# A change to a kernel

A Trainium2 kernel in raw Bass. Each change is traced through the code before it is run; then its result is given, and at the end why.

## The inputs

From the reference program:

~~~python
kernel_name = 'mk_audio_tower_d1_tok_audfeat1024_r4_b118d9'
~~~

The reference program's inputs, by name, type and shape:

~~~text
x: float32 [64, 80, 125]
L0_tok_W: float32 [640, 256]
L0_tok_b: float32 [256]
L0_tok_gamma: float32 [256]
L0_tok_beta: float32 [256]
L0_attn_w_q: float32 [256, 256]
L0_attn_w_k: float32 [256, 256]
L0_attn_w_v: float32 [256, 256]
L0_attn_w_o: float32 [256, 256]
L0_ffn_gate_w: float32 [8, 256]
L0_ffn_gate_b: float32 [8]
L0_ffn_w1: float32 [8, 256, 1024]
L0_ffn_b1: float32 [8, 1024]
L0_ffn_w2: float32 [8, 1024, 256]
L0_ffn_b2: float32 [8, 256]
~~~

## The kernel

This version passes the check below. Parts that the changes do not touch are left out, as marked.

~~~python
from contextlib import ExitStack, contextmanager
import numpy as np
import concourse.bass as bass
from concourse import mybir
B, MELS, FRAMES = 64, 80, 125
PF, HOP, NP = 8, 4, 30
D, NH, HD = 256, 16, 16
E, FF = 8, 1024
P = 128
PADN = 32
BPT = P // PADN
TILES = B // BPT
KC = D // P
HC = FF // P
G, GH = 4, 4
GD = GH * HD
SLOT_TILES = B * NP * 2 // P + E - 1
BEYOND = 4096
EPS = 1e-5
MAGIC = 1.5 * 2.0 ** 23
C_IDENT, C_MEAN, C_SAME, C_REP, C_TRI, C_ONES = (P * i for i in range(6))
C_SLOTMASK = 6 * P
C_BMASK = C_SLOTMASK + GH
C_DMASK = C_BMASK + BPT
# ... lines 25 to 31 left out
def constants():
# ... lines 33 to 44 left out
    c[:, C_DMASK:C_DMASK + PADN] = p[:, None] % PADN == np.arange(PADN)
    c[:, C_VALID] = valid
    c[:, C_DOWN:C_DOWN + E] = E - np.arange(E)
    c[:, C_TILE:C_TILE + SLOT_TILES] = np.arange(SLOT_TILES)
    c[:, C_HMASK:C_HMASK + GD] = p[:, None] // PADN == np.arange(GD) // HD
    c[:, C_TOKEN:C_TOKEN + 2 * TILES] = np.tile(np.arange(TILES) * BPT, 2) + p[:, None] // PADN
# ... lines 51 to 56 stand in the diff
    def add(self, ins):
        ins.then_inc(self.sem, 1)
        self.n += 1
    def wait(self):
        self.eng.wait_ge(self.sem, self.base + self.n)
    def __call__(self, ins):
        self.add(ins)
        self.wait()
    @contextmanager
    def loop(self, start, end, steps):
        before = self.base + self.n
        with self.eng.Fori(start, end) as i:
            self.base, self.n = before + (i - start) * steps, 0
            yield i
            assert self.n == steps, (self.n, steps)
        self.base, self.n = before + (end - start) * steps, 0
def build(nc, xp, wt, rows, attn_w, gate_w, gate_b, w1, b1, w2, b2, const_in, out):
    f32, bf16, i32, u32 = mybir.dt.float32, mybir.dt.bfloat16, mybir.dt.int32, mybir.dt.uint32
    ALU, ACT, AX = mybir.AluOpType, mybir.ActivationFunctionType, mybir.AxisListType
    xs = nc.dram_tensor("normed_rows", (TILES * P, D), f32).ap()
    out_rows = out.rearrange("b n d -> (b n) d")
    ctx = ExitStack()
    with ctx:
        def sb(name, shape, dt=f32):
            return ctx.enter_context(nc.sbuf_tensor(name, shape, dt))
        def sem(name):
            return ctx.enter_context(nc.semaphore(name))
        W1 = sb("W1", [P, E, KC, FF])
        W2 = sb("W2", [P, E, HC, D])
        H = sb("H", [P, TILES, D])
        X = sb("X", [P, TILES, D])
        CO = sb("CO", [P, C_ALL])
        IDB = sb("IDB", [P, P], bf16)
        W2flat = W2[:, :, :, :].rearrange("p e h d -> p (e h d)")
        at = [0]
        def carve(shape, dt=f32):
            n = int(np.prod(shape))
            words = n if dt == f32 else n // 2
            ap = W2flat[:, at[0]:at[0] + words]
            at[0] += words
            if dt != f32:
                ap = ap.bitcast(dt)
            names = "abcde"[:len(shape)]
# ... lines 100 to 106 stand in the diff
        TV = carve([KC, D], bf16)
        QS = [carve([G, P], bf16) for _ in range(2)]
        KH = carve([G, P], bf16)
        KL = carve([G, P], bf16)
        KXH = [carve([G, GH, P], bf16) for _ in range(2)]
        KXL = [carve([G, GH, P], bf16) for _ in range(2)]
        S = carve([G * GH, PADN])
        PR = carve([G * GH, PADN])
# ... lines 115 to 121 stand in the diff
        MX = carve([G * GH])
        RS = carve([G * GH])
        XQR = carve([KC, BPT, GH, PADN], bf16)
# ... lines 125 to 136 stand in the diff
        B1 = sb("B1", [P, E * HC])
        B2 = sb("B2", [P, E, D])
        R = sb("R", [P, 10, TILES, E])
        GATE = sb("GATE", [P, 2, TILES])
        SLOT = sb("SLOT", [P, 2, TILES])
        SLOTT = sb("SLOTT", [P, 2, TILES])
# ... lines 143 to 157 left out
        HP = QI[:, :, :].rearrange("p t d -> p (t d)").bitcast(f32).rearrange("p (u h) -> p u h", u=2)
        HT = sb("HT", [P, HC, P])
        Y = sb("Y", [P, 2, D])
        PS = [ctx.enter_context(nc.psum_tensor(f"PS{i}", [P, 512], f32)) for i in range(8)]
        psT = PS[0][:, 0:KC * P].rearrange("p (k n) -> p k n", k=KC)
        psQ, psK = (PS[i][:, :].rearrange("p (g n) -> p g n", g=G) for i in (1, 2))
# ... lines 164 to 170 stand in the diff
        s_embed_w_in = sem("embed_w_in")
        s_attn_w_in = sem("attn_w_in")
        s_misc_in = sem("misc_in")
        s_w1_in = sem("w1_in")
        s_w2_in = sem("w2_in")
        s_idb = sem("idb")
        s_abs_sums = sem("abs_sums")
# ... lines 178 to 185 stand in the diff
        s_scale_rep = sem("scale_rep")
        s_scales_read = sem("scales_read")
        s_quantised = sem("quantised")
        s_q_turned = sem("q_turned")
        s_qT = sem("qT")
# ... lines 191 to 204 left out
        s_pT = sem("pT")
        s_mixed = sem("mixed")
# ... lines 207 to 218 stand in the diff
        s_ranked = sem("ranked")
        s_experts_known = sem("experts_known")
# ... lines 221 to 228 left out
        s_rows_out = sem("rows_out")
# ... lines 230 to 238 left out
        s_pool_waits = sem("pool_waits")
        s_cleared = sem("cleared")
# ... lines 241 to 248 stand in the diff
                eng.wait_ge(semaphore, n)
        def const(a, n):
            return CO[:, a:a + n]
        block = ctx.enter_context(nc.Block())
        @block.sync
        def _(eng):
# ... lines 255 to 271 stand in the diff
            for e in range(E // 2, E):
                eng.dma_start(W2[:, e, :, :], w2[e].rearrange("(h p) d -> p h d", p=P)).then_inc(s_w2_in, 16)
        @block.tensor
# ... lines 275 to 310 stand in the diff
                for m, ps, done in ((0, psQ, s_q_made), (1, psK, s_k_made)):
                    if m:
                        free(pe, s_k_low, t)
                    for g in range(G):
                        for k in range(KC):
                            last = mm(ps[:, g, :], TQK[:, k, m, g, :, :], XQR[:, k, :, 0, :], start=k == 0, stop=k == KC - 1)
# ... lines 317 to 348 left out
            def attention(t, u, first=False, ahead=2):
                if ahead >= 1:
                    project(t + 1)
                if ahead >= 2:
                    turn_tile(t + 2)
# ... lines 354 to 360 stand in the diff
            project(0)
            turn_tile(1)
            attention(0, 0, first=True)
            attention(1, 1)
            with pe.Fori(1, TILES // 2 - 1) as i:
                for u in range(2):
                    attention(2 * i + u, u)
# ... lines 368 to 401 stand in the diff
            mm(PS[2][:, 0:TILES * E], const(C_ONES, P), oh, start=True, stop=True).then_inc(s_ranked, 1)
            pe.wait_ge(s_row_hot, 1)
# ... lines 404 to 435 left out
            def output(t):
                e = expert(t)
                pe.wait_ge(s_hT, t + 1)
                free(pe, s_y_biased, t)
                for h in range(HC):
# ... lines 441 to 447 stand in the diff
            pe.wait_ge(s_w2_in, 16 * E)
            def experts(i):
# ... lines 450 to 466 left out
        def _(act):
            act.dma_start(AW, attn_w).then_inc(s_attn_w_in, 16)
# ... lines 469 to 485 stand in the diff
                for k in range(KC):
                    last = nc.scalar.activation(
                        XQR[:, k], psT[:, k, :].rearrange("p (b n) -> p b n", b=BPT).unsqueeze(2).to_broadcast([P, BPT, GH, PADN]),
                        ACT.Copy)
                last.then_inc(s_qT, 1)
            def split(t, u):
                act.wait_ge(s_q_made, t + 1)
                free(act, s_scored, t - 1)
                nc.scalar.activation(QS[u], psQ, ACT.Copy).then_inc(s_q_hi, 1)
                act.wait_ge(s_k_made, t + 1)
                free(act, s_k_spread_high, t)
                free(act, s_k_low, t)
                nc.scalar.activation(KH, psK, ACT.Copy).then_inc(s_k_hi, 1)
            def take_probs(t):
                act.wait_ge(s_p_turned, t + 1)
                free(act, s_mixed, t)
                nc.scalar.activation(PT, psPT, ACT.Copy).then_inc(s_pT, 1)
            def exps(t):
                act.wait_ge(s_s_centred, t + 1)
                free(act, s_p_turned, t)
                nc.scalar.activation(PR[:, :, 0:NP], S[:, :, 0:NP], ACT.Exp).then_inc(s_probs, 1)
# ... lines 507 to 517 left out
            act.wait_ge(s_cleared, 1)
            attention(0, 0, first=True)
            attention(1, 1)
            with act.Fori(1, TILES // 2 - 1) as i:
                for u in range(2):
                    attention(2 * i + u, u)
# ... lines 524 to 547 stand in the diff
                act.wait_ge(s_xg_turned, t + 1)
                free(act, s_hidden, t - 1)
                nc.scalar.activation(XGT[:, u, :, :], psT, ACT.Copy).then_inc(s_xgT, 1)
            def relu(t):
                e = act.value_load(EI[0:1, bass.ds(t, 1)], min_val=0, max_val=E - 1)
                act.wait_ge(s_h_turned, t + 1)
                free(act, s_y_made, t)
                for h in range(HC):
                    last = nc.scalar.activation(HT[:, h, :], PS[5 + h // 4][:, (h % 4) * P:(h % 4 + 1) * P], ACT.Relu,
                                                bias=B1[:, bass.ds(e * HC + h, 1)])
# ... lines 558 to 573 left out
        def _(pool):
# ... lines 575 to 581 left out
            def centre(t):
                pool.wait_ge(s_s_max, t + 1)
                pool.tensor_tensor(S[:, :, 0:NP], S[:, :, 0:NP], MX.unsqueeze(2).to_broadcast([P, G * GH, NP]),
                                   ALU.subtract).then_inc(s_s_centred, 1)
            def attention(t, u, ahead=1):
# ... lines 587 to 592 stand in the diff
            with pool.Fori(1, TILES // 2 - 1) as i:
                for u in range(2):
# ... lines 595 to 597 left out
            def gather(t, u):
                free(pool, s_xg_turned, t - 1)
                pool.sem_inc(s_pool_waits, 1)
                pool.tensor_copy(SIDX[:, 0, u:u + 1], TAKE[:, bass.ds(t, 1)]).then_inc(s_take_idx, 1)
                pool.wait_ge(s_take_idx, t + 1)
                pool.sem_inc(s_pool_waits, 1)
                pool.indirect_dma_start(XG[:, u, :], None, xs,
                                        bass.IndirectOffsetOnAxis(ap=SIDX[:, 0, u:u + 1], axis=0)).then_inc(s_xg_in[u], 16)
            def give(t, u):
                pool.tensor_copy(SIDX[:, 1, u:u + 1], GIVE[:, bass.ds(t, 1)]).then_inc(s_give_idx, 1)
                pool.wait_ge(s_give_idx, t + 1)
                pool.wait_ge(s_y_ready, t + 1)
                free(pool, s_y_added, 16 * t)
                pool.sem_inc(s_pool_waits, 1)
                pool.indirect_dma_start(out_rows, bass.IndirectOffsetOnAxis(ap=SIDX[:, 1, u:u + 1], axis=0), Y[:, u, :],
# ... lines 613 to 619 stand in the diff
            def experts(i):
                for u in range(2):
# ... lines 622 to 633 left out
        def _(dve):
            v = nc.vector
            step = Chain(dve, s_dve_step)
# ... lines 637 to 734 stand in the diff
                                   scale.to_broadcast([P, TILES, PADN]), ALU.mult, ALU.mult).then_inc(s_scales_read, 1)
            dve.wait_ge(s_scales_read, 1)
            def split(t, u):
                dve.wait_ge(s_q_hi, t + 1)
                v.tensor_tensor(QS[u][GD:P], psQ[GD:P], QS[u][GD:P], ALU.subtract).then_inc(s_q_split, 1)
                dve.wait_ge(s_k_hi, t + 1)
                free(dve, s_k_spread, t)
                v.tensor_tensor(KL, psK, KH, ALU.subtract).then_inc(s_k_low, 1)
                dve.wait_ge(s_k_low, t + 1)
                free(dve, s_scored, t - 1)
                for h in range(GH):
                    last = v.tensor_scalar(KXL[u][:, :, h, :], KL, CO[:, C_SLOTMASK + h:C_SLOTMASK + h + 1], None, ALU.mult)
                last.then_inc(s_k_spread, 1)
            def scale_scores(t):
                dve.wait_ge(s_scored, t + 1)
                free(dve, s_probs, t)
                v.tensor_tensor(S, psS[:, :].rearrange("p (h n) -> p h n", n=PADN),
                                SIG[:, bass.ds(t, 1), :].to_broadcast([P, G * GH, PADN]), ALU.mult).then_inc(s_s_scaled, 1)
                dve.wait_ge(s_s_scaled, t + 1)
                v.tensor_reduce(MX, S[:, :, 0:NP], AX.X, ALU.max).then_inc(s_s_max, 1)
# ... lines 755 to 781 left out
            step.wait()
            split(0, 0)
            spread_v(0, 0)
            attention(0, 0, first=True)
            attention(1, 1)
            with step.loop(1, TILES // 2 - 1, 2) as i:
                for u in range(2):
                    attention(2 * i + u, u)
# ... lines 790 to 810 stand in the diff
                return SM[:, i, :].unsqueeze(2).to_broadcast([P, TILES, E])
            down = const(C_DOWN, E).unsqueeze(1).to_broadcast([P, TILES, E])
            step(v.tensor_reduce(col(0), r(1), AX.X, ALU.max))
            v.tensor_tensor(r(2), r(1), wide(0), ALU.subtract).then_inc(s_logits_centred, 1)
            dve.wait_ge(s_logits_exp, 1)
            step(v.tensor_reduce(col(1), r(1), AX.X, ALU.add))
# ... lines 817 to 835 left out
            count = R[:, a, TILES - 1, :]
# ... lines 837 to 851 left out
            v.tensor_scalar(EI[:, :], EF[:, :], float(E - 1), None, ALU.min).then_inc(s_experts_known, 1)
# ... lines 853 to 861 left out
            step(v.tensor_scalar(SLOTT[:, :, :], SLOTT[:, :, :], MAGIC, -MAGIC, ALU.add, ALU.add))
            step(v.scalar_tensor_tensor(SLOT[:, :, :], SLOTT[:, :, :], -float(P), SLOT[:, :, :], ALU.mult, ALU.add))
            step.add(v.tensor_copy(FACT[:, 0:2], const(C_TOKEN, 4 * TILES).rearrange("p (f k t) -> p f k t", f=2, k=2)))
            step(v.tensor_copy(FACT[:, 2], GATE[:, :, :]))
# ... lines 866 to 872 stand in the diff
            hot = TILE1[:, 0].rearrange("p k t s -> p (k t) s")
            v.tensor_tensor(hot, flat(SLOTT[:, :, :]).to_broadcast(pairs),
                            const(C_TILE, SLOT_TILES).unsqueeze(1).to_broadcast(pairs), ALU.is_equal).then_inc(s_tile_hot, 1)
            rows = [P, 2 * TILES, P]
            v.tensor_tensor(ROW1.rearrange("p k t r -> p (k t) r"), flat(SLOT[:, :, :]).to_broadcast(rows),
                            const(C_ROW, P).unsqueeze(1).to_broadcast(rows), ALU.is_equal).then_inc(s_row_hot, 1)
# ... lines 879 to 898 left out
            def take_y(t, u, i):
# ... lines 900 to 902 left out
                v.tensor_tensor(Y[:, u, :], PS[7][:, 0:D], B2[:, e, :], ALU.add).then_inc(s_y_biased, 1)
                dve.wait_ge(s_y_biased, t + 1)
                v.tensor_scalar(Y[:, u, :], Y[:, u, :], SGATE[:, bass.ds(t, 1)], None, ALU.mult).then_inc(s_y_ready, 1)
# ... lines 906 to 918 left out
def kernel(x, L0_tok_W, L0_tok_b, L0_tok_gamma, L0_tok_beta, L0_attn_w_q, L0_attn_w_k, L0_attn_w_v, L0_attn_w_o,
# ... lines 920 to 928 left out
    xp = pixels.reshape(TILES, BPT, 5, P, PADN).transpose(0, 3, 2, 1, 4).reshape(TILES, P, 5, P)
# ... lines 930 to 951 left out
~~~

## The check

Each version is built for the chip and then run in the instruction-level simulator with its race detector on. The run must end, and the outputs must be finite and agree with the reference within bounds. A version can fail by a data race, a semaphore race, a deadlock, NaN or inf, wrong values, a read of memory that it has not written, or a refusal by the build. The simulator fills memory that was never written with NaN and refuses most reads of bytes that still belong to an earlier tile.

## Change 1, to the kernel above

~~~diff
--- before.py
+++ after.py
@@ -51,6 +51,18 @@
     c[:, C_TOKEN + 2 * TILES:C_ROW] = p[:, None] % PADN
     c[:, C_ROW:C_ROW + P] = p
     return c
+QT = 4
+XPB = 4
+BEFORE_ATTENTION = """a0 w0 b0 a1 w1 b1 c0 a2 d0 w2 e0 b2 c1 f0 a3 d1 w3 b3 e1 g0 c2 f1 h0 d2 g1 e2 c3 f2 h1 d3 g2 e3 f3
+    h2 g3 s0 h3""".split()
+AFTER_ATTENTION = """c0 c1 d0 c2 d1 e0 c3 d2 e1 f0 d3 e2 f1 g0 e3 f2 g1 h0 f3 g2 t0 h1 o0 g3 t1 h2 x0 o1 t2 h3 y0 x1 o2 t3 y1 x2
+    o3 y2 x3 y3""".split()
+def follow(order, steps):
+    for step in order:
+        if step[0] in steps:
+            steps[step[0]](int(step[1]))
+def tiles_of(q):
+    return range(QT * q, QT * (q + 1))
 class Chain:
     def __init__(self, eng, sem):
         self.eng, self.sem, self.base, self.n = eng, sem, 0, 0
@@ -100,7 +112,7 @@
             kw = dict(zip(names, shape))
             return ap if len(shape) == 1 else ap.rearrange(f"p ({' '.join(names)}) -> p {' '.join(names)}", **kw)
         WT = carve([5, D])
-        XP = [carve([5, P]) for _ in range(2)]
+        XP = [carve([5, P]) for _ in range(XPB)]
         ROWS = carve([3, D])
         AW = carve([4, KC * D])
         TQK = carve([KC, 2, G, 2, GD], bf16)
@@ -115,7 +127,7 @@
         PT = carve([G, P])
         VX = [W2flat[:, u * BPT * G * (GD + GH):(u + 1) * BPT * G * (GD + GH)].rearrange(
             "p (b g c) -> p b g c", b=BPT, g=G) for u in range(2)]
-        assert 2 * BPT * G * (GD + GH) <= 2 * 5 * D
+        assert 2 * BPT * G * (GD + GH) <= 5 * D + XPB * 5 * P
         SIG = carve([TILES, PADN])
         DV = carve([TILES, BPT])
         SREP = carve([TILES * BPT])
@@ -125,12 +137,11 @@
         assert at[0] <= E * HC * D
         QI = sb("QI", [P, TILES, D], bf16)
         TO = sb("TO", [P, KC, D], bf16)
-        XQT = sb("XQT", [P, KC, P], bf16)
-        XF = sb("XF", [P, D])
-        XT = sb("XT", [P, KC, P])
+        XQT = sb("XQT", [P, 2, KC, P], bf16)
+        XT = sb("XT", [P, 2, KC, P])
         ST = sb("ST", [P, TILES, 6])
         MV = sb("MV", [P, 2, TILES])
-        SM = sb("SM", [P, 10, TILES])
+        SM = sb("SM", [P, 11, TILES])
         AL = sb("AL", [P, 4, 4])
         GW = sb("GW", [P, KC, E])
         GB = sb("GB", [P, E])
@@ -164,7 +175,10 @@
         psV = [PS[3 + j // 2][:, (j % 2) * D:(j % 2 + 1) * D] for j in range(BPT)]
         psS = PS[5]
         psPT = PS[6][:, :].rearrange("p (g n) -> p g n", g=G)
-        psO = PS[7][:, 0:D]
+        psT2 = [PS[i][:, 0:KC * P].rearrange("p (k n) -> p k n", k=KC) for i in (0, 1)]
+        psO = [PS[7][:, 0:D], PS[2][:, 0:D]]
+        psM = [PS[3 + q][:, 0:QT] for q in range(TILES // QT)]
+        psL = PS[3]
         psA = PS[7][:, 0:G * (GD + GH)].rearrange("p (g c) -> p g c", g=G)
         psE = [PS[1][:, 0:D], PS[2][:, 0:D]]
         s_const_in = sem("const_in")
@@ -178,8 +192,6 @@
         s_abs_total = sem("abs_total")
         s_embedded = sem("embedded")
         s_biased = sem("biased")
-        s_sqrt_in = sem("sqrt_in")
-        s_sqrt_out = sem("sqrt_out")
         s_part_sums = sem("part_sums")
         s_batch_means = sem("batch_means")
         s_scale_diag = sem("scale_diag")
@@ -207,12 +219,8 @@
         s_attended = sem("attended")
         s_o_made = sem("o_made")
         s_h_new = sem("h_new")
-        s_x2_made = sem("x2_made")
-        s_x2_fixed = sem("x2_fixed")
-        s_x2_turned = sem("x2_turned")
         s_x2T = sem("x2T")
         s_logits_made = sem("logits_made")
-        s_logits_in = sem("logits_in")
         s_logits_centred = sem("logits_centred")
         s_logits_exp = sem("logits_exp")
         s_picks = sem("picks")
@@ -241,8 +249,19 @@
         s_k_spread_high = sem("k_spread_high")
         s_s_max = sem("s_max")
         s_dve_step = sem("dve_step")
-        s_act_step = sem("act_step")
-        s_xp_in = [sem(f"xp_in{u}") for u in range(2)]
+        s_xp_in = [sem(f"xp_in{u}") for u in range(XPB)]
+        KINDS = ("token", "row", "batch", "batch2", "row2")
+        s_var = {k: sem(f"var_{k}") for k in KINDS}
+        s_dev = {k: sem(f"dev_{k}") for k in KINDS}
+        s_factors = {k: sem(f"factors_{k}") for k in KINDS}
+        s_normed = {k: sem(f"normed_{k}") for k in KINDS}
+        s_tokens = sem("tokens")
+        s_gamma_done = sem("gamma_done")
+        s_to_int = sem("to_int")
+        s_to_int_done = sem("to_int_done")
+        s_o_turned = sem("o_turned")
+        s_oT = sem("oT")
+        s_x2_turned = sem("x2_turned")
         s_xg_in = [sem(f"xg_in{u}") for u in range(2)]
         def free(eng, semaphore, n):
             if not (isinstance(n, int) and n <= 0):
@@ -255,17 +274,23 @@
             eng.dma_start(CO[:, :], const_in).then_inc(s_const_in, 16)
             eng.dma_start(WT, wt).then_inc(s_embed_w_in, 16)
             eng.dma_start(ROWS, rows).then_inc(s_embed_w_in, 16)
-            for u in range(2):
+            for u in range(XPB):
                 eng.dma_start(XP[u], xp[u]).then_inc(s_xp_in[u], 16)
-            with eng.Fori(0, TILES // 2 - 1) as i:
-                for u in range(2):
-                    eng.wait_ge(s_embedded, 2 * i + u + 1)
-                    eng.dma_start(XP[u], xp[bass.ds(2 * i + u + 2, 1)].rearrange("o p c n -> (o p) c n")).then_inc(s_xp_in[u], 16)
+            with eng.Fori(0, TILES // XPB - 1) as i:
+                for u in range(XPB):
+                    t = XPB * i + u
+                    eng.wait_ge(s_embedded, t + 1)
+                    eng.dma_start(XP[u], xp[bass.ds(t + XPB, 1)].rearrange("o p c n -> (o p) c n")).then_inc(s_xp_in[u], 16)
+            for e in range(E):
+                eng.dma_start(W1[:, e, :, :], w1[e].rearrange("(k p) h -> p k h", p=P)).then_inc(s_w1_in, 16)
+            eng.dma_start(B2[:, :, :], b2).then_inc(s_w1_in, 16)
             eng.wait_ge(s_attended, TILES)
             for e in range(E // 2):
                 eng.dma_start(W2[:, e, :, :], w2[e].rearrange("(h p) d -> p h d", p=P)).then_inc(s_w2_in, 16)
-            eng.wait_ge(s_x2_made, TILES)
-            eng.dma_start(xs.rearrange("(t p) d -> p t d", p=P), X[:, :, :]).then_inc(s_rows_out, 16)
+            xs4 = xs.rearrange("(t p) d -> p t d", p=P)
+            for q in range(TILES // QT):
+                eng.wait_ge(s_normed["row2"], q + 1)
+                eng.dma_start(xs4[:, QT * q:QT * (q + 1), :], X[:, QT * q:QT * (q + 1), :]).then_inc(s_rows_out, 16)
             o4 = out.rearrange("(t j) n d -> j n t d", j=BPT)
             for j in range(BPT):
                 eng.dma_start(o4[j], H[PADN * j:PADN * j + NP, :, :]).then_inc(s_residual_out, 16)
@@ -275,36 +300,34 @@
         def _(pe):
             mm = nc.tensor.matmul
             pe.wait_ge(s_const_in, 16)
-            pe.wait_ge(s_abs_sums, 1)
-            mm(PS[0][:, 0:4], const(C_ONES, P), AL[:, 0, :], start=True, stop=True).then_inc(s_abs_total, 1)
             pe.wait_ge(s_embed_w_in, 32)
-            def embed(i, u, free):
-                pe.wait_ge(s_xp_in[u], 16 * (i + 1))
-                if free is not None:
-                    pe.wait_ge(s_biased, free)
-                for k in range(5):
-                    last = mm(psE[u], XP[u][:, k, :], WT[:, k, :], start=k == 0, stop=k == 4)
-                last.then_inc(s_embedded, 1)
-            for u in range(2):
-                embed(0, u, None)
-            with pe.Fori(1, TILES // 2) as i:
-                for u in range(2):
-                    embed(i, u, 2 * i + u - 1)
-            def batch_means(n):
-                for m in range(2):
-                    pe.wait_ge(s_part_sums, 2 * n + m + 1)
-                    mm(PS[0][:, 0:TILES], const(C_MEAN, P), SM[:, m, :], start=True, stop=True).then_inc(s_batch_means, 1)
-            batch_means(0)
+            def embed(q):
+                for t in tiles_of(q):
+                    pe.wait_ge(s_xp_in[t % XPB], 16 * (t // XPB + 1))
+                    free(pe, s_biased, t - 1)
+                    for k in range(5):
+                        last = mm(psE[t % 2], XP[t % XPB][:, k, :], WT[:, k, :], start=k == 0, stop=k == 4)
+                    last.then_inc(s_embedded, 1)
+            def weight_sums(q):
+                if q == 0:
+                    pe.wait_ge(s_abs_sums, 1)
+                    mm(PS[0][:, 0:4], const(C_ONES, P), AL[:, 0, :], start=True, stop=True).then_inc(s_abs_total, 1)
+            means = [0]
+            def batch_mean(q, row=0):
+                means[0] += 1
+                pe.wait_ge(s_part_sums, means[0])
+                mm(psM[q], const(C_MEAN, P), SM[:, row, QT * q:QT * (q + 1)], start=True, stop=True).then_inc(s_batch_means, 1)
+            follow(BEFORE_ATTENTION[:BEFORE_ATTENTION.index("s0")], {"a": embed, "w": weight_sums, "d": batch_mean})
             pe.wait_ge(s_scale_diag, 2)
             mm(PS[1][:, 0:TILES * BPT], const(C_REP, P), DV.rearrange("p t b -> p (t b)"), start=True, stop=True).then_inc(s_scale_rep, 1)
             mm(PS[2][:, :], const(C_SAME, P), SIG.rearrange("p t n -> p (t n)"), start=True, stop=True).then_inc(s_scale_rep, 1)
-            def turn(t):
+            def turn(t, ps):
                 for k in range(KC):
-                    last = mm(psT[:, k, :], QI[:, t, k * P:(k + 1) * P], IDB[:, :], start=True, stop=True)
+                    last = mm(ps[:, k, :], QI[:, t, k * P:(k + 1) * P], IDB[:, :], start=True, stop=True)
                 return last
             def turn_tile(t):
                 free(pe, s_qT, t)
-                turn(t).then_inc(s_q_turned, 1)
+                turn(t, psT).then_inc(s_q_turned, 1)
             def project(t):
                 pe.wait_ge(s_qT, t + 1)
                 free(pe, s_q_split, t)
@@ -354,7 +377,7 @@
                 score(t, u)
                 if not first:
                     mix(t - 1, 1 - u)
-            pe.wait_ge(s_quantised, 1)
+            pe.wait_ge(s_quantised, TILES // QT)
             pe.wait_ge(s_scales_read, 1)
             pe.wait_ge(s_idb, 1)
             turn_tile(0)
@@ -368,34 +391,40 @@
             attention(TILES - 2, 0, ahead=1)
             attention(TILES - 1, 1, ahead=0)
             mix(TILES - 1, 1)
-            batch_means(1)
-            pe.wait_ge(s_quantised, 2)
-            def project_out(t):
-                pe.wait_ge(s_qT, t + TILES)
-                turn(t).then_inc(s_q_turned, 1)
-                pe.wait_ge(s_qT, t + TILES + 1)
-                free(pe, s_h_new, t)
+            def turn_out(t):
+                free(pe, s_oT, t - 1)
+                turn(t, psT2[t % 2]).then_inc(s_o_turned, 1)
+            def project_out(q):
+                pe.wait_ge(s_quantised, TILES // QT + q + 1)
+                turn_out(QT * q)
+                for t in tiles_of(q):
+                    if t + 1 in tiles_of(q):
+                        turn_out(t + 1)
+                    pe.wait_ge(s_oT, t + 1)
+                    free(pe, s_h_new, t - 1)
+                    for k in range(KC):
+                        last = mm(psO[t % 2], XQT[:, t % 2, k, :], TO[:, k, :], start=k == 0, stop=k == KC - 1)
+                    last.then_inc(s_o_made, 1)
+            def turn_rows(t):
+                if t < 2:
+                    pe.wait_ge(s_oT, min(TILES, 4 * QT))
+                else:
+                    pe.wait_ge(s_x2T, t - 1)
                 for k in range(KC):
-                    last = mm(psO, XQT[:, k, :], TO[:, k, :], start=k == 0, stop=k == KC - 1)
-                last.then_inc(s_o_made, 1)
-            project_out(0)
-            with pe.Fori(1, TILES) as t:
-                project_out(t)
-            pe.wait_ge(s_misc_in, 64)
-            def logits(t):
-                pe.wait_ge(s_x2_fixed, t + 1)
-                free(pe, s_x2T, t)
-                for k in range(KC):
-                    last = nc.tensor.transpose(psT[:, k, :], XF[:, k * P:(k + 1) * P], const(C_IDENT, P))
+                    last = nc.tensor.transpose(psT2[t % 2][:, k, :], X[:, t, k * P:(k + 1) * P], const(C_IDENT, P))
                 last.then_inc(s_x2_turned, 1)
-                pe.wait_ge(s_x2T, t + 1)
-                free(pe, s_logits_in, t)
-                for k in range(KC):
-                    last = mm(PS[1][:, 0:E], XT[:, k, :], GW[:, k, :], start=k == 0, stop=k == KC - 1)
-                last.then_inc(s_logits_made, 1)
-            logits(0)
-            with pe.Fori(1, TILES) as t:
-                logits(t)
+            def logits(q):
+                pe.wait_ge(s_misc_in, 48)
+                pe.wait_ge(s_normed["row2"], q + 1)
+                turn_rows(QT * q)
+                for t in tiles_of(q):
+                    if t + 1 in tiles_of(q):
+                        turn_rows(t + 1)
+                    pe.wait_ge(s_x2T, t + 1)
+                    for k in range(KC):
+                        last = mm(psL[:, t * E:(t + 1) * E], XT[:, t % 2, k, :], GW[:, k, :], start=k == 0, stop=k == KC - 1)
+                    last.then_inc(s_logits_made, 1)
+            follow(AFTER_ATTENTION, {"c": batch_mean, "d": lambda q: batch_mean(q, 1), "t": project_out, "y": logits})
             pe.wait_ge(s_picks, 1)
             oh = R[:, 0, :, :].rearrange("p t e -> p (t e)")
             mm(PS[1][:, 0:TILES * E], const(C_TRI, P), oh, start=True, stop=True).then_inc(s_ranked, 1)
@@ -441,7 +470,7 @@
                     last = mm(PS[7][:, 0:D], HT[:, h, :], W2[:, e, h, :], start=h == 0, stop=h == HC - 1)
                 last.then_inc(s_y_made, 1)
             pe.wait_ge(s_experts_known, 1)
-            pe.wait_ge(s_w1_in, 16 * E)
+            pe.wait_ge(s_w1_in, 16 * (E + 1))
             turn_x(0, 0, 0)
             hidden(0, 0)
             turn_x(1, 1, 0)
@@ -469,17 +498,29 @@
             act.dma_start(GW[:, :, :], gate_w).then_inc(s_misc_in, 16)
             act.dma_start(GB[:, :], gate_b).then_inc(s_misc_in, 16)
             act.dma_start(B1[:, :], b1).then_inc(s_misc_in, 16)
-            act.dma_start(B2[:, :, :], b2).then_inc(s_misc_in, 16)
-            for e in range(E):
-                act.dma_start(W1[:, e, :, :], w1[e].rearrange("(k p) h -> p k h", p=P)).then_inc(s_w1_in, 16)
-            def roots(n, count):
-                for m in range(count):
-                    act.wait_ge(s_sqrt_in, n + m + 1)
-                    nc.scalar.activation(SM[:, 3, :], SM[:, 2, :], ACT.Sqrt).then_inc(s_sqrt_out, 1)
-            roots(0, 3)
-            def take_turned(t, n):
-                act.wait_ge(s_q_turned, n + 1)
-                nc.scalar.activation(XQT[:, :, :], psT, ACT.Copy).then_inc(s_qT, 1)
+            def tile_col(row, t):
+                return SM[:, row, t:t + 1]
+            def root(kind):
+                def step(q):
+                    act.wait_ge(s_var[kind], q + 1)
+                    nc.scalar.activation(SM[:, 3, QT * q:QT * (q + 1)], SM[:, 2, QT * q:QT * (q + 1)], ACT.Sqrt).then_inc(s_dev[kind], 1)
+                return step
+            def norm(kind, src):
+                def step(q):
+                    act.wait_ge(s_factors[kind], q + 1)
+                    for t in tiles_of(q):
+                        last = nc.scalar.activation(X[:, t, :], src[:, t, :], ACT.Identity, scale=tile_col(8, t), bias=tile_col(9, t))
+                    last.then_inc(s_normed[kind], 1)
+                return step
+            def to_int_range(first):
+                def step(q):
+                    act.wait_ge(s_to_int, first + q + 1)
+                    for t in tiles_of(q):
+                        last = nc.scalar.activation(X[:, t, :], X[:, t, :], ACT.Copy, scale=tile_col(10, t))
+                    last.then_inc(s_to_int_done, 1)
+                return step
+            follow(BEFORE_ATTENTION, {"a": root("token"), "b": norm("token", X), "c": root("row"), "e": root("batch"),
+                                      "f": norm("batch", H), "g": to_int_range(0)})
             def turned(t):
                 act.wait_ge(s_q_turned, t + 1)
                 free(act, s_v_made, t)
@@ -524,24 +565,18 @@
             attention(TILES - 2, 0, ahead=1)
             attention(TILES - 1, 1, ahead=0)
             take_probs(TILES - 1)
-            roots(3, 1)
-            def turned_out(t):
-                free(act, s_o_made, t)
-                take_turned(t, t + TILES)
-            turned_out(0)
-            with act.Fori(1, TILES) as t:
-                turned_out(t)
-            roots(4, 1)
-            def tokens_turned(t):
-                act.wait_ge(s_x2_made, t + 1)
-                free(act, s_x2_turned, t)
-                nc.scalar.activation(XF[:, :], X[:, t, :], ACT.Copy).then_inc(s_x2_fixed, 1)
-                act.wait_ge(s_x2_turned, t + 1)
-                free(act, s_logits_made, t)
-                nc.scalar.activation(XT[:, :, :], psT, ACT.Copy).then_inc(s_x2T, 1)
-            tokens_turned(0)
-            with act.Fori(1, TILES) as t:
-                tokens_turned(t)
+            def take_turned_out(q):
+                for t in tiles_of(q):
+                    act.wait_ge(s_o_turned, t + 1)
+                    free(act, s_o_made, t - 1)
+                    nc.scalar.activation(XQT[:, t % 2], psT2[t % 2], ACT.Copy).then_inc(s_oT, 1)
+            def take_turned_rows(q):
+                for t in tiles_of(q):
+                    act.wait_ge(s_x2_turned, t + 1)
+                    free(act, s_logits_made, t - 1)
+                    nc.scalar.activation(XT[:, t % 2], psT2[t % 2], ACT.Copy).then_inc(s_x2T, 1)
+            follow(AFTER_ATTENTION, {"e": root("batch2"), "f": norm("batch2", X), "g": to_int_range(TILES // QT),
+                                     "t": take_turned_out, "o": root("row2"), "x": norm("row2", H), "y": take_turned_rows})
             act.wait_ge(s_logits_centred, 1)
             nc.scalar.activation(R[:, 1, :, :], R[:, 2, :, :], ACT.Exp).then_inc(s_logits_exp, 1)
             def take_x(t, u):
@@ -587,6 +622,14 @@
                 if ahead:
                     spread(t + 1, 1 - u)
                 centre(t)
+            def scale_tokens(q):
+                x, h = (a[:, QT * q:QT * (q + 1), :] for a in (X, H))
+                pool.wait_ge(s_embed_w_in, 32)
+                pool.wait_ge(s_normed["token"], q + 1)
+                pool.tensor_tensor(x, x, ROWS[:, 1:2, :].to_broadcast([P, QT, D]), ALU.mult).then_inc(s_gamma_done, 1)
+                pool.wait_ge(s_gamma_done, q + 1)
+                pool.tensor_tensor(h, x, ROWS[:, 2:3, :].to_broadcast([P, QT, D]), ALU.add).then_inc(s_tokens, 1)
+            follow(BEFORE_ATTENTION, {"b": scale_tokens})
             spread(0, 0)
             attention(0, 0)
             attention(1, 1)
@@ -613,7 +656,7 @@
                                         None, bounds_check=B * NP - 1, oob_is_err=False,
                                         compute_op=ALU.add).then_inc(s_y_added, 16)
             pool.wait_ge(s_tables_known, 1)
-            pool.wait_ge(s_rows_out, 16)
+            pool.wait_ge(s_rows_out, 16 * (TILES // QT))
             gather(0, 0)
             gather(1, 1)
             pool.wait_ge(s_residual_out, 16 * BPT)
@@ -637,98 +680,127 @@
             MEAN, VAR = MV[:, 0, :], MV[:, 1, :]
             def col(i):
                 return SM[:, i, :]
-            def root_inverse(n):
-                dve.wait_ge(s_sqrt_out, n + 1)
-                step(v.reciprocal(col(4), col(3)))
-                step(v.tensor_tensor(col(5), col(4), col(4), ALU.mult))
-                step(v.tensor_tensor(col(5), col(5), col(2), ALU.mult))
-                step(v.tensor_scalar(col(5), col(5), -0.5, 1.5, ALU.mult, ALU.add))
-                step(v.tensor_tensor(col(4), col(4), col(5), ALU.mult))
-            def row_stats(src):
-                with step.loop(0, TILES, 1) as t:
+            means_asked = [0]
+            def part(a, q):
+                return a[:, QT * q:QT * (q + 1)]
+            def moments(src, q, ask_mean=False):
+                for t in tiles_of(q):
                     step.add(v.bn_stats(ST[:, t, :], src[:, t, :]))
                 step.wait()
-                step.add(v.tensor_tensor(MEAN, ST[:, :, 1], ST[:, :, 4], ALU.add))
-                step.add(v.tensor_tensor(col(5), ST[:, :, 1], ST[:, :, 4], ALU.subtract))
-                step(v.tensor_tensor(VAR, ST[:, :, 2], ST[:, :, 5], ALU.add))
-                step.add(v.tensor_scalar(MEAN, MEAN, 0.5, None, ALU.mult))
-                step(v.scalar_tensor_tensor(col(5), col(5), 0.25, col(5), ALU.mult, ALU.mult))
-                step(v.scalar_tensor_tensor(VAR, VAR, 1.0 / D, col(5), ALU.mult, ALU.add))
-            def row_norms(src, n):
-                row_stats(src)
-                v.tensor_scalar(col(2), VAR, EPS, None, ALU.add).then_inc(s_sqrt_in, 1)
-                dve.wait_ge(s_sqrt_in, n + 1)
-                root_inverse(n)
-            def quantise(n):
-                row_stats(X)
-                v.tensor_copy(col(0), MEAN).then_inc(s_part_sums, 1)
-                dve.wait_ge(s_batch_means, 2 * n + 1)
-                step(v.tensor_copy(col(7), PS[0][:, 0:TILES]))
-                step(v.tensor_tensor(col(5), MEAN, col(7), ALU.subtract))
-                step(v.tensor_tensor(col(5), col(5), col(5), ALU.mult))
-                v.tensor_tensor(col(1), col(5), VAR, ALU.add).then_inc(s_part_sums, 1)
-                dve.wait_ge(s_batch_means, 2 * n + 2)
-                r = 2 if n == 0 else 3
-                v.tensor_scalar(col(2), PS[0][:, 0:TILES], EPS, None, ALU.add).then_inc(s_sqrt_in, 1)
-                dve.wait_ge(s_sqrt_in, r + 1)
-                root_inverse(r)
-                with step.loop(0, TILES, 1) as t:
-                    step.add(v.tensor_scalar(X[:, t, :], X[:, t, :], SM[:, 7, bass.ds(t, 1)], SM[:, 4, bass.ds(t, 1)],
-                                             ALU.subtract, ALU.mult))
+                st = ST[:, QT * q:QT * (q + 1), :]
+                mean, var, m5 = part(MEAN, q), part(VAR, q), part(col(5), q)
+                step.add(v.tensor_tensor(mean, st[:, :, 1], st[:, :, 4], ALU.add))
+                step.add(v.tensor_tensor(m5, st[:, :, 1], st[:, :, 4], ALU.subtract))
+                step(v.tensor_tensor(var, st[:, :, 2], st[:, :, 5], ALU.add))
+                step.add(v.tensor_scalar(mean, mean, 0.5, None, ALU.mult))
+                step(v.scalar_tensor_tensor(m5, m5, 0.25, m5, ALU.mult, ALU.mult))
+                step(v.scalar_tensor_tensor(var, var, 1.0 / D, m5, ALU.mult, ALU.add))
+            def ask_root(kind, q, var):
+                v.tensor_scalar(part(col(2), q), var, EPS, None, ALU.add).then_inc(s_var[kind], 1)
+            def inverse(kind, q, dst):
+                c2, c3, c4, c5 = (part(col(i), q) for i in (2, 3, 4, 5))
+                dve.wait_ge(s_var[kind], q + 1)
+                dve.wait_ge(s_dev[kind], q + 1)
+                step(v.reciprocal(c4, c3))
+                step(v.tensor_tensor(c5, c4, c4, ALU.mult))
+                step(v.tensor_tensor(c5, c5, c2, ALU.mult))
+                step(v.tensor_scalar(c5, c5, -0.5, 1.5, ALU.mult, ALU.add))
+                step(v.tensor_tensor(part(col(dst), q), c4, c5, ALU.mult))
+            def factors(kind, q, mean):
+                v.scalar_tensor_tensor(part(col(9), q), mean, -1.0, part(col(8), q), ALU.mult, ALU.mult).then_inc(s_factors[kind], 1)
+            def ask_batch_mean(ins):
+                ins.then_inc(s_part_sums, 1)
+                means_asked[0] += 1
+                return means_asked[0]
+            asked = {}
+            def to_int_factor(first, kind):
+                def do(q):
+                    dve.wait_ge(s_normed[kind], q + 1)
+                    c5, c6, c8 = (part(col(i), q) for i in (5, 6, 8))
+                    step(v.tensor_reduce(c5, X[:, QT * q:QT * (q + 1), :], AX.X, ALU.max, apply_absolute_value=True))
+                    step(v.tensor_scalar(c5, c5, 1e-5, None, ALU.max))
+                    step(v.reciprocal(c8, c5))
+                    v.tensor_scalar(part(col(10), q), c8, 127.0, None, ALU.mult).then_inc(s_to_int, 1)
+                    if first:
+                        step.add(v.tensor_scalar(c6, c5, 1.0 / 127.0, AL[:, 1, 3:4], ALU.mult, ALU.mult))
+                    else:
+                        step.add(v.tensor_scalar(c6, c5, 1.0 / 127.0, None, ALU.mult))
+                return do
+            def round_int(first):
+                def do(q):
+                    x = X[:, QT * q:QT * (q + 1), :]
+                    dve.wait_ge(s_to_int_done, first + q + 1)
+                    step(v.tensor_scalar(x, x, -128.0, 127.0, ALU.max, ALU.min))
+                    v.tensor_scalar(QI[:, QT * q:QT * (q + 1), :], x, MAGIC, -MAGIC, ALU.add, ALU.add).then_inc(s_quantised, 1)
+                    if q == TILES // QT - 1:
+                        dve.wait_ge(s_quantised, first + q + 1)
+                return do
+            awv = AW.rearrange("p m (k g c) -> p m k g c", k=KC, g=G)
+            def ternary(part):
+                if part == 0:
+                    v.tensor_copy(IDB[:, :], const(C_IDENT, P)).then_inc(s_idb, 1)
+                    dve.wait_ge(s_attn_w_in, 16)
+                    v.tensor_reduce(AL[:, 0, :], AW, AX.X, ALU.add, apply_absolute_value=True).then_inc(s_abs_sums, 1)
+                if part == 1:
+                    dve.wait_ge(s_abs_total, 1)
+                    step(v.tensor_scalar(AL[:, 1, :], PS[0][:, 0:4], 1.0 / (D * D), 1e-5, ALU.mult, ALU.max))
+                    step(v.reciprocal(AL[:, 2, :], AL[:, 1, :]))
+                    for m in range(4):
+                        step.add(v.tensor_scalar(AW[:, m, :], AW[:, m, :], AL[:, 2, m:m + 1], MAGIC, ALU.mult, ALU.add))
+                if part == 2:
+                    step.wait()
+                    step(v.tensor_scalar(AW, AW, -MAGIC, 1.0, ALU.add, ALU.min))
+                    for k in range(KC):
+                        step.add(v.tensor_scalar(TQK[:, k, 0, :, 0, :], awv[:, 0, k, :, :], -1.0, None, ALU.max))
+                if part == 3:
+                    for m in range(2):
+                        for r in range(2):
+                            for k in range(KC):
+                                if m or r:
+                                    step.add(v.tensor_scalar(TQK[:, k, m, :, r, :], awv[:, m, k, :, :], -1.0, None, ALU.max))
+                    for m, dst in ((2, TV), (3, TO[:, :, :])):
+                        step.add(v.tensor_scalar(dst, AW[:, m, :].rearrange("p (k c) -> p k c", k=KC), -1.0, None, ALU.max))
+                    step.add(v.tensor_scalar(AL[:, 3, 0:1], AL[:, 1, 0:1], AL[:, 1, 1:2], HD ** -0.5, ALU.mult, ALU.mult))
+                    v.memset(PR, 0.0).then_inc(s_cleared, 1)
+            def token_moments(q):
+                for t in tiles_of(q):
+                    dve.wait_ge(s_embedded, t + 1)
+                    v.tensor_tensor(X[:, t, :], psE[t % 2], ROWS[:, 0, :], ALU.add).then_inc(s_biased, 1)
+                dve.wait_ge(s_biased, QT * (q + 1))
+                moments(X, q)
+                ask_root("token", q, part(VAR, q))
+            def token_factors(q):
+                inverse("token", q, 8)
+                factors("token", q, part(MEAN, q))
+            def row_moments(q):
+                dve.wait_ge(s_tokens, q + 1)
+                moments(H, q)
+                ask_root("row", q, part(VAR, q))
+            def normed_squares(q):
+                inverse("row", q, 7)
+                step(v.tensor_tensor(part(col(0), q), part(VAR, q), part(col(7), q), ALU.mult))
+                asked[q] = ask_batch_mean(v.tensor_tensor(part(col(0), q), part(col(0), q), part(col(7), q), ALU.mult))
+            def batch_root(kind):
+                def do(q):
+                    dve.wait_ge(s_batch_means, asked[q])
+                    ask_root(kind, q, psM[q])
+                return do
+            def row_and_batch_factors(q):
+                inverse("batch", q, 8)
+                step(v.tensor_tensor(part(col(8), q), part(col(8), q), part(col(7), q), ALU.mult))
+                factors("batch", q, part(MEAN, q))
+            def scale_layouts(q):
                 step.wait()
-                step(v.tensor_reduce(col(5), X[:, :, :], AX.X, ALU.max, apply_absolute_value=True))
-                step(v.tensor_scalar(col(5), col(5), 1e-5, None, ALU.max))
-                step.add(v.tensor_scalar(col(6), col(5), 1.0 / 127.0, None, ALU.mult))
-                step(v.reciprocal(col(8), col(5)))
-                step(v.tensor_scalar(col(8), col(8), 127.0, None, ALU.mult))
-                with step.loop(0, TILES, 1) as t:
-                    step.add(v.tensor_scalar(X[:, t, :], X[:, t, :], SM[:, 8, bass.ds(t, 1)], MAGIC, ALU.mult, ALU.add))
-                step.wait()
-                step(v.tensor_scalar(X[:, :, :], X[:, :, :], MAGIC - 128.0, MAGIC + 127.0, ALU.max, ALU.min))
-                v.tensor_scalar(QI[:, :, :], X[:, :, :], -MAGIC, None, ALU.add).then_inc(s_quantised, 1)
-                dve.wait_ge(s_quantised, n + 1)
+                v.tensor_tensor(DV, scale.to_broadcast([P, TILES, BPT]),
+                                const(C_BMASK, BPT).unsqueeze(1).to_broadcast([P, TILES, BPT]), ALU.mult).then_inc(s_scale_diag, 1)
+                v.tensor_tensor(SIG, scale.to_broadcast([P, TILES, PADN]),
+                                const(C_DMASK, PADN).unsqueeze(1).to_broadcast([P, TILES, PADN]), ALU.mult).then_inc(s_scale_diag, 1)
+            scale = SM[:, 6, :].unsqueeze(2)
             dve.wait_ge(s_const_in, 16)
-            v.tensor_copy(IDB[:, :], const(C_IDENT, P)).then_inc(s_idb, 1)
-            dve.wait_ge(s_attn_w_in, 16)
-            v.tensor_reduce(AL[:, 0, :], AW, AX.X, ALU.add, apply_absolute_value=True).then_inc(s_abs_sums, 1)
-            dve.wait_ge(s_abs_total, 1)
-            step(v.tensor_scalar(AL[:, 1, :], PS[0][:, 0:4], 1.0 / (D * D), 1e-5, ALU.mult, ALU.max))
-            step(v.reciprocal(AL[:, 2, :], AL[:, 1, :]))
-            for m in range(4):
-                step.add(v.tensor_scalar(AW[:, m, :], AW[:, m, :], AL[:, 2, m:m + 1], MAGIC, ALU.mult, ALU.add))
-            step.wait()
-            step(v.tensor_scalar(AW, AW, -MAGIC, 1.0, ALU.add, ALU.min))
-            awv = AW.rearrange("p m (k g c) -> p m k g c", k=KC, g=G)
-            for m in range(2):
-                for r in range(2):
-                    for k in range(KC):
-                        step.add(v.tensor_scalar(TQK[:, k, m, :, r, :], awv[:, m, k, :, :], -1.0, None, ALU.max))
-            for m, dst in ((2, TV), (3, TO[:, :, :])):
-                step.add(v.tensor_scalar(dst, AW[:, m, :].rearrange("p (k c) -> p k c", k=KC), -1.0, None, ALU.max))
-            step(v.tensor_scalar(AL[:, 3, 0:1], AL[:, 1, 0:1], AL[:, 1, 1:2], HD ** -0.5, ALU.mult, ALU.mult))
-            v.memset(PR, 0.0).then_inc(s_cleared, 1)
             dve.wait_ge(s_embed_w_in, 32)
-            with dve.Fori(0, TILES // 2) as i:
-                for u in range(2):
-                    dve.wait_ge(s_embedded, 2 * i + u + 1)
-                    v.tensor_tensor(X[:, 2 * i + u, :], psE[u], ROWS[:, 0, :], ALU.add).then_inc(s_biased, 1)
-            dve.wait_ge(s_biased, TILES)
-            row_norms(X, 0)
-            with step.loop(0, TILES, 1) as t:
-                step.add(v.tensor_scalar(X[:, t, :], X[:, t, :], MV[:, 0, bass.ds(t, 1)], SM[:, 4, bass.ds(t, 1)], ALU.subtract, ALU.mult))
-            step.wait()
-            step(v.tensor_tensor(X[:, :, :], X[:, :, :], ROWS[:, 1:2, :].to_broadcast([P, TILES, D]), ALU.mult))
-            step(v.tensor_tensor(H[:, :, :], X[:, :, :], ROWS[:, 2:3, :].to_broadcast([P, TILES, D]), ALU.add))
-            row_norms(H, 1)
-            with step.loop(0, TILES, 1) as t:
-                step.add(v.tensor_scalar(X[:, t, :], H[:, t, :], MV[:, 0, bass.ds(t, 1)], SM[:, 4, bass.ds(t, 1)], ALU.subtract, ALU.mult))
-            step.wait()
-            quantise(0)
-            scale = SM[:, 6, :].unsqueeze(2)
-            v.tensor_tensor(DV, scale.to_broadcast([P, TILES, BPT]),
-                            const(C_BMASK, BPT).unsqueeze(1).to_broadcast([P, TILES, BPT]), ALU.mult).then_inc(s_scale_diag, 1)
-            v.tensor_tensor(SIG, scale.to_broadcast([P, TILES, PADN]),
-                            const(C_DMASK, PADN).unsqueeze(1).to_broadcast([P, TILES, PADN]), ALU.mult).then_inc(s_scale_diag, 1)
+            follow(BEFORE_ATTENTION, {"a": token_moments, "w": ternary, "b": token_factors, "c": row_moments, "d": normed_squares,
+                                      "e": batch_root("batch"), "f": row_and_batch_factors, "g": to_int_factor(0, "batch"),
+                                      "s": scale_layouts, "h": round_int(0)})
             dve.wait_ge(s_scale_rep, 2)
             step(v.tensor_scalar(SREP, PS[1][:, 0:TILES * BPT], AL[:, 1, 2:3], None, ALU.mult))
             v.scalar_tensor_tensor(SIG, PS[2][:, :].rearrange("p (t n) -> p t n", t=TILES), AL[:, 3, 0:1],
@@ -790,21 +862,36 @@
             attention(TILES - 2, 0)
             attention(TILES - 1, 1, ahead=0)
             attend(TILES - 1)
-            quantise(1)
-            step.add(v.tensor_scalar(col(6), col(6), AL[:, 1, 3:4], None, ALU.mult))
-            step.wait()
-            with dve.Fori(0, TILES) as t:
-                dve.wait_ge(s_o_made, t + 1)
-                v.scalar_tensor_tensor(H[:, t, :], psO, SM[:, 6, bass.ds(t, 1)], H[:, t, :], ALU.mult, ALU.add).then_inc(s_h_new, 1)
-            dve.wait_ge(s_h_new, TILES)
-            row_norms(H, 4)
-            with dve.Fori(0, TILES) as t:
-                v.tensor_scalar(X[:, t, :], H[:, t, :], MV[:, 0, bass.ds(t, 1)], SM[:, 4, bass.ds(t, 1)], ALU.subtract, ALU.mult).then_inc(s_x2_made, 1)
-            dve.wait_ge(s_misc_in, 64)
-            with dve.Fori(0, TILES) as t:
-                dve.wait_ge(s_logits_made, t + 1)
-                v.tensor_tensor(R[:, 1, t, :], PS[1][:, 0:E], GB[:, :], ALU.add).then_inc(s_logits_in, 1)
-            dve.wait_ge(s_logits_in, TILES)
+            def out_mean(q):
+                moments(X, q)
+                asked[q] = ask_batch_mean(v.tensor_copy(part(col(0), q), part(MEAN, q)))
+            def out_squares(q):
+                dve.wait_ge(s_batch_means, asked[q])
+                c5, c7 = part(col(5), q), part(col(7), q)
+                step(v.tensor_copy(c7, psM[q]))
+                step(v.tensor_tensor(c5, part(MEAN, q), c7, ALU.subtract))
+                step(v.tensor_tensor(c5, c5, c5, ALU.mult))
+                asked[q] = ask_batch_mean(v.tensor_tensor(part(col(1), q), c5, part(VAR, q), ALU.add))
+            def out_factors(q):
+                inverse("batch2", q, 8)
+                factors("batch2", q, part(col(7), q))
+            def add_attention(q):
+                for t in tiles_of(q):
+                    dve.wait_ge(s_o_made, t + 1)
+                    v.scalar_tensor_tensor(H[:, t, :], psO[t % 2], SM[:, 6, t:t + 1], H[:, t, :], ALU.mult, ALU.add).then_inc(s_h_new, 1)
+                dve.wait_ge(s_h_new, QT * (q + 1))
+                moments(H, q)
+                ask_root("row2", q, part(VAR, q))
+            def row_factors(q):
+                inverse("row2", q, 8)
+                factors("row2", q, part(MEAN, q))
+            follow(AFTER_ATTENTION, {"c": out_mean, "d": out_squares, "e": batch_root("batch2"), "f": out_factors,
+                                     "g": to_int_factor(TILES // QT, "batch2"), "h": round_int(TILES // QT),
+                                     "o": add_attention, "x": row_factors})
+            dve.wait_ge(s_misc_in, 48)
+            dve.wait_ge(s_logits_made, TILES)
+            step(v.tensor_tensor(R[:, 1, :, :], psL[:, 0:TILES * E].rearrange("p (t e) -> p t e", e=E),
+                                 GB[:, :].unsqueeze(1).to_broadcast([P, TILES, E]), ALU.add))
             def r(i):
                 return R[:, i, :, :]
             def wide(i):
@@ -866,7 +953,7 @@
             step(v.tensor_tensor(REST[:, :, :], GATE[:, :, :], FACT[:, 2], ALU.subtract))
             step(v.tensor_copy(FACT[:, 3], REST[:, :, :]))
             step(v.tensor_tensor(FACT[:, 4], REST[:, :, :], FACT[:, 3], ALU.subtract))
-            dve.wait_ge(s_rows_out, 16)
+            dve.wait_ge(s_rows_out, 16 * (TILES // QT))
             pairs = [P, 2 * TILES, SLOT_TILES]
             def flat(ap):
                 return ap.rearrange("p k t -> p (k t)").unsqueeze(2)
~~~

### Trace

1. The diff, hunk by hunk.
- Adds `QT = 4`, `XPB = 4`, two order strings, `follow`, `tiles_of`.
- `XP` grows to 4 buffers inside W2; the VX assert is restated.
- `XQT` and `XT` gain a slot dimension, `XF` goes, `SM` gets 11 rows.
- PSUM: `psT2` on PS0/PS1, `psO` on PS7/PS2, `psM` on PS3..PS6, `psL` on PS3.
- Semaphores: sqrt, `s_x2_made`, `s_x2_fixed`, `s_logits_in` and act_step ones go; per-kind `s_var`, `s_dev`, `s_factors`, `s_normed` arrive, with `s_o_turned`, `s_oT` and others.
- Sync: 4-deep pixel loads; W1 and B2 loads move here; row stores in quarters.
- PE: embed, means, output projection and logits follow the strings.
- ACT: roots, norms, scaling and PSUM copies follow them.
- Pool: `scale_tokens`, and a `s_rows_out` wait of 64.
- DVE: the normalisation and quantisation in quarters, then logits in one read.

2. Space. With B=64 and BPT=4, TILES=16. The carve in words: WT 1280, XP 2560, ROWS 768, AW 2048 gives 6656. TQK 1024, TV 256, QS 512, KH and KL 512, KXH 2048, KXL 2048 gives 13056. S, PR, PT and SIG at 512 each give 15104. DV 64, SREP 64, MX 16, RS 16, XQR 512 gives 15776. The assert limit is 8·8·256=16384. VX needs 2·4·4·68=2176 words against 1280+2560=3840. Both asserts hold. SBUF outside the carve grows by about 0.6 KB, so that sum is skipped.

3. Pixel loads. Could a buffer be overwritten early? `eng.wait_ge(s_embedded, t + 1)` precedes the load of tile t+4 into slot u=t%4. PE waits `16 * (t // XPB + 1)`: tile 0 needs 16, tile 7 needs 32 on slot 3, tile 15 needs 64. The loop runs i=0..2, so each slot gets 4 loads. The counts agree.

4. Embedding banks. `free(pe, s_biased, t - 1)`: tile 2 waits for 1, so DVE has read tile 0 from PS1 first. Tile 15 waits for 14. Meanwhile weight sums use PS0 and means use PS3..PS6, which are different banks.

5. Means before attention. DVE asks in order d0..d3, and PE answers with `means[0]` 1..4 in the same order. `batch_root` waits `asked[q]`. After attention both follow c0 c1 d0 c2 d1 c3 d2 d3 with counts 5..12. For q=0, d0 rewrites PS3 only after `step(v.tensor_copy(c7, psM[q]))` and a later increment; that closes the bank question.

6. Shared SM columns. Does DVE overwrite col 8 or 9 while ACT reads? In f0, batch factors come after c0 waited `s_tokens`, which follows `s_normed["token"]`. In g, `dve.wait_ge(s_normed[kind], q + 1)` precedes the write of c8. Col 10 is rewritten after attention, beyond h's `s_to_int_done` wait. MEAN is rewritten by `row_moments` only after the same `s_tokens` chain. No overlap remains.

7. Operands. Pool's `scale_tokens` touches X, H and ROWS, all SBUF; the Trainium skill's PSUM page forbids GpSimd only PSUM. ACT's scale and bias are `[P,1]` columns, which its ScalarE page allows.

8. DMA counts. AW is on its own semaphore; GW, GB and B1 give 48, matching `pe.wait_ge(s_misc_in, 48)`. W1 is 8 loads plus B2, and PE waits 16·9. The row stores give 64 and both readers wait for 64.

9. The order after attention, filtered per engine from `AFTER_ATTENTION`.
- PE: c0 c1 d0 c2 d1 c3 d2 d3 t0 t1 t2 y0 t3 y1 y2 y3.
- ACT tail: g2 t0 o0 g3 t1 x0 o1 t2 y0 x1 o2 t3 y1 x2 o3 y2 x3 y3.
- DVE tail: g2 h1 o0 g3 h2 x0 o1 h3 x1 o2 x2 o3 x3.

10. t0 on PE: `s_quantised` ≥ 5 comes from h0. `turn_out(0)` has wait bound -1, `turn_out(1)` bound 0, so both go at once. Tile 0 waits `s_oT` ≥ 1 from ACT. `turn_out(2)` waits `s_oT` ≥ 1. Tile 2's `free(pe, s_h_new, 1)` needs DVE's o0, which waits `s_o_made` ≥ 1. This moves. t1 needs h1, and t2 needs h2, whose `s_to_int_done` ≥ 7 comes from ACT's g2, before t0 on ACT. After t2, `s_o_turned`=12 and `s_oT`=12.

11. y0 on PE, the next item. `logits(0)` passes the 48 wait; `s_normed["row2"]` ≥ 1 comes from ACT's x0, which is before t2 there and needs DVE's x0. Then `turn_rows(0)` takes the branch `if t < 2` and executes `pe.wait_ge(s_oT, min(TILES, 4 * QT))`, i.e. `min(16, 16)` = 16. Can `s_oT` reach 16 here?

12. The only increment of `s_oT` is in ACT's `take_turned_out`, one per tile after `act.wait_ge(s_o_turned, t + 1)`. Tiles 12..15 need `s_o_turned` ≥ 13..16. Those increments come from `turn_out(12..15)`, called only within `project_out(3)`, PE's item t3, which stands after y0 on the same PE stream. Within t2, `if t + 1 in tiles_of(q)` stops `turn_out(12)` from being issued early. So `s_oT` stays at 12 and PE waits for 16 with the producer behind it.

13. Could another engine release it? ACT finishes t2 and stands in y0 at `s_x2_turned` ≥ 1, which PE has not incremented. Its own t3 is behind that. DVE passes x1 (`s_dev["row2"]` ≥ 2 came from ACT's o1) and o2 (`s_o_made` 12), then stops in x2 at `s_dev["row2"]` ≥ 3, since ACT's o2 follows y0. Sync waits for the second or later `s_normed["row2"]`, and Pool for later tables. All are stuck.

14. Remaining places. `psL` in PS3 is written after psM[0] was read by DVE in e0, ordered through `s_normed`. `turn_rows(2)` would wait `s_x2T` ≥ 1, the right slot reuse. XT reuse under `free(act, s_logits_made, t - 1)` fits two slots. None of these is reached before the stop.

15. Weighing. Nothing in the printed lines before y0 shows a race, a bad operand or a lack of space; some attention lines are left out and unjudged. The wait for 16 in `turn_rows(0)`, ahead of t3 on the same engine, holds on every schedule. The forecast is a deadlock with PE on `s_oT`.

Verdict before the run: it deadlocks (chance of passing: 2 in 100).

### Result

The version deadlocked.

~~~text
DeadlockException: Deadlock detected!
simulate(): machine quiescent with 54 timeline(s) still parked — deadlock:
  core 0 I-123: parked on SemWait { wait: SyncWait { sync_type: semaphore, id: 191, ant_name: Some("normed_row2"), wait_mode: sem_ge_imm, wait_value: Some(2), wait_reg: None }, receive_overhead_ns: 0 }
  core 0 I-2287: parked on SemWait { wait: SyncWait { sync_type: semaphore, id: 198, ant_name: Some("x2_turned"), wait_mode: sem_ge_imm, wait_value: Some(1), wait_reg: None }, receive_overhead_ns: 8 }
  core 0 I-2969: parked on SemWait { wait: SyncWait { sync_type: semaphore, id: 158, ant_name: Some("tables_known"), wait_mode: sem_ge_imm, wait_value: Some(1), wait_reg: None }, receive_overhead_ns: 8 }
  core 0 I-4122: parked on SemWait { wait: SyncWait { sync_type: semaphore, id: 181, ant_name: Some("dev_row2"), wait_mode: sem_ge_imm, wait_value: Some(3), wait_reg: None }, receive_overhead_ns: 7 }
[cut]
~~~

## Trying a fix

Steps 11 to 13 found this. The cut message's `x2_turned` ≥ 1, `dev_row2` ≥ 3 and `normed_row2` ≥ 2 are the parked followers. Before y0 only `turn_out(0..11)` have run, so `turn_rows` must wait for `s_oT` ≥ 12, the last earlier reads of `psT2`.

~~~diff
--- before.py
+++ after.py
@@ -408,5 +408,5 @@
             def turn_rows(t):
                 if t < 2:
-                    pe.wait_ge(s_oT, min(TILES, 4 * QT))
+                    pe.wait_ge(s_oT, min(TILES, 3 * QT))
                 else:
                     pe.wait_ge(s_x2T, t - 1)
~~~

ACT supplies the twelfth `s_oT` in t2, ahead of its y0, so PE passes. The new risk is slot reuse between logits and t3: y0 ends with `s_x2T` ≥ 4 and t3 with `s_oT` ≥ 16, so each reader is done before PS0 or PS1 is rewritten. Filtering the later steps shows no other cycle. Left-out lines and a value or race fault after y0 remain the doubt. Chance of passing: 90 in 100.

The patched version passed the check.

The patched version's run ends with outputs that agree, which shows that a count of 12 is reached at y0; it does not show that a smaller count would fail. It was not run on a chip. This cures the fault and gives up no overlap: `project_out(2)` already waits for 12 in tile 11, so the new wait adds no order. PS0 alone would need 11. Putting y0 behind t3 in `AFTER_ATTENTION` would also mend it, at the cost of that interleaving.

## Why change 1 failed

The deciding rule comes from the code: a wait that cannot reach its count without later instructions of its own stream cannot end. The Trainium skill's page on debugging hangs lists unsatisfiable semaphore waits as a cause, so a chip would hang too (not run). Before the change, `project_out` ran over all tiles before the first `logits`, so no wait in `logits` stood ahead of an output projection.

The trace in hindsight. Steps 11 and 12 decided it, and both hold. Step 13 named the stuck engines, and the printed lines bear it out for ACT, DVE, sync and Pool, while PE's own wait on `s_oT` is not among them; for sync, where it said "second or later", the run shows the second. Step 15 set aside the left-out attention lines as unjudged; both runs got past attention. The slot reuse in step 14 lay behind the stop in the failing run; the patched version ran through it and passed.

To carry over. When work on one engine is interleaved by an order string, compare each wait's fixed total with the increments that can arrive, from any engine, without a later instruction of that same engine's stream; a total taken from a run-to-the-end order can lie behind the wait itself.
